# Reordered prologue (input loads, layernorm transposes, first projections, LoRA preparation, weight and stack DMAs) and in-place residual output in a fused attention and gated LoRA kernel

A Trainium2 kernel in raw Bass, reviewed for correctness before it was run.

## The reference

~~~python
import numpy as np
import jax
import jax.numpy as jnp
def _softmax(x, axis=-1):
    return jax.nn.softmax(x, axis=axis)
def _gelu(x):
    return jax.nn.gelu(x, approximate=True)
def _silu(x):
    return jax.nn.silu(x)
def _sigmoid(x):
    return jax.nn.sigmoid(x)
def _layernorm(x, axis=-1, eps=1e-05):
    m = jnp.mean(x, axis=axis, keepdims=True)
    v = jnp.var(x, axis=axis, keepdims=True)
    return (x - m) / jnp.sqrt(v + eps)
def _scatter_add(tgt, idx, src, axis=0):
    return tgt.at[idx].add(src)
def _segment_sum(src, seg, n):
    return jax.ops.segment_sum(src, seg, n)
kernel_name = 'mk_recurrent_d1_jaxref_r8_d2db1f'
def setup_inputs(seed: int=0):
    np.random.seed(seed)
    _w = jnp.asarray
    def _L0_attn_setup():
        import jax, jax.numpy as jnp
        import numpy as np
        import math
        HIDDEN = 512
        NUM_HEADS = 32
        HEAD_DIM = HIDDEN // NUM_HEADS
        SCALE = 1.0 / HEAD_DIM
        def _alibi_slopes(n_heads: int) -> np.ndarray:
            cp2 = 2 ** math.floor(math.log2(n_heads))
            base = 2 ** (-2 ** (-(math.log2(cp2) - 3)))
            slopes = base ** np.arange(1, cp2 + 1, dtype=np.float32)
            if cp2 != n_heads:
                extra_base = 2 ** (-2 ** (-(math.log2(2 * cp2) - 3)))
                n_rem = min(cp2, n_heads - cp2)
                extra = extra_base ** np.arange(1, 1 + 2 * n_rem, 2, dtype=np.float32)
                slopes = np.concatenate([slopes, extra])
            return slopes.astype(np.float32)
        key = jax.random.key(seed)
        k1, k2, k3, k4, k5 = jax.random.split(key, 5)
        B, S = (2, 256)
        return {'hidden_states': jax.random.normal(k1, (B, S, HIDDEN), dtype=jnp.float32), 'w_attn': jax.random.normal(k2, (HIDDEN, 3 * HIDDEN), dtype=jnp.float32) * 0.02, 'b_attn': jnp.zeros((3 * HIDDEN,), dtype=jnp.float32), 'w_proj': jax.random.normal(k3, (HIDDEN, HIDDEN), dtype=jnp.float32) * 0.02, 'b_proj': jnp.zeros((HIDDEN,), dtype=jnp.float32)}
    _L0_attn_in = _L0_attn_setup()
    def _L0_ffn_setup():
        import jax, jax.numpy as jnp
        import numpy as np
        B, T, D_IN, D_OUT = (8, 256, 512, 512)
        N_LORAS, RANK = (16, 32)
        SCALING = 1.0
        key = jax.random.key(seed)
        ks = jax.random.split(key, 8)
        std = 1.0 / D_IN ** 0.5
        x = jax.random.normal(ks[0], (B, T, D_IN), dtype=jnp.float32)
        idx = jax.random.randint(ks[1], (B,), 0, N_LORAS)
        gate = jax.nn.one_hot(idx, N_LORAS, dtype=jnp.float32)
        kernel = jax.random.normal(ks[2], (D_IN, D_OUT), dtype=jnp.float32) * std
        bias = jnp.zeros((D_OUT,), dtype=jnp.float32)
        lora_A = jax.random.normal(ks[3], (N_LORAS, RANK, D_IN), dtype=jnp.float32) * std
        lora_B = jax.random.normal(ks[4], (N_LORAS, D_OUT, RANK), dtype=jnp.float32) * 0.01
        lora_A_shared = jax.random.normal(ks[5], (RANK, D_IN), dtype=jnp.float32) * std
        lora_B_shared = jax.random.normal(ks[6], (D_OUT, RANK), dtype=jnp.float32) * 0.01
        return {'x': x, 'gate': gate, 'kernel': kernel, 'bias': bias, 'lora_A': lora_A, 'lora_B': lora_B, 'lora_A_shared': lora_A_shared, 'lora_B_shared': lora_B_shared}
    _L0_ffn_in = _L0_ffn_setup()
    _d = {'L0_attn_hidden_states': _L0_attn_in['hidden_states'], 'L0_attn_w_attn': _L0_attn_in['w_attn'], 'L0_attn_b_attn': _L0_attn_in['b_attn'], 'L0_attn_w_proj': _L0_attn_in['w_proj'], 'L0_attn_b_proj': _L0_attn_in['b_proj'], 'L0_ffn_gate': _L0_ffn_in['gate'], 'L0_ffn_kernel': _L0_ffn_in['kernel'], 'L0_ffn_bias': _L0_ffn_in['bias'], 'L0_ffn_lora_A': _L0_ffn_in['lora_A'], 'L0_ffn_lora_B': _L0_ffn_in['lora_B'], 'L0_ffn_lora_A_shared': _L0_ffn_in['lora_A_shared'], 'L0_ffn_lora_B_shared': _L0_ffn_in['lora_B_shared']}
    _x0 = _d['L0_attn_hidden_states']
    _d['L0_attn_hidden_states'] = jax.random.normal(jax.random.fold_in(jax.random.key(seed), 1), (2, 1024, 512), dtype=_x0.dtype)
    del _x0
    return _d
def reference(L0_attn_hidden_states, L0_attn_w_attn, L0_attn_b_attn, L0_attn_w_proj, L0_attn_b_proj, L0_ffn_gate, L0_ffn_kernel, L0_ffn_bias, L0_ffn_lora_A, L0_ffn_lora_B, L0_ffn_lora_A_shared, L0_ffn_lora_B_shared):
    def _L0_attn_ref(hidden_states, w_attn, b_attn, w_proj, b_proj):
        import jax, jax.numpy as jnp
        import numpy as np
        import math
        HIDDEN = 512
        NUM_HEADS = 32
        HEAD_DIM = HIDDEN // NUM_HEADS
        SCALE = 1.0 / HEAD_DIM
        def _alibi_slopes(n_heads: int) -> np.ndarray:
            cp2 = 2 ** math.floor(math.log2(n_heads))
            base = 2 ** (-2 ** (-(math.log2(cp2) - 3)))
            slopes = base ** np.arange(1, cp2 + 1, dtype=np.float32)
            if cp2 != n_heads:
                extra_base = 2 ** (-2 ** (-(math.log2(2 * cp2) - 3)))
                n_rem = min(cp2, n_heads - cp2)
                extra = extra_base ** np.arange(1, 1 + 2 * n_rem, 2, dtype=np.float32)
                slopes = np.concatenate([slopes, extra])
            return slopes.astype(np.float32)
        B, S, _ = hidden_states.shape
        H, D = (NUM_HEADS, HEAD_DIM)
        qkv = hidden_states @ w_attn + b_attn
        q, k, v = jnp.split(qkv, 3, axis=-1)
        q = q.reshape(B, S, H, D)
        k = k.reshape(B, S, H, D)
        v = v.reshape(B, S, H, D)
        scores = jnp.einsum('bqhd,bkhd->bhqk', q, k) * SCALE
        slopes = jnp.asarray(_alibi_slopes(H))
        pos = jnp.arange(S)
        rel = pos[None, :] - pos[:, None]
        bias = slopes[:, None, None] * rel[None, :, :]
        causal = rel <= 0
        scores = jnp.where(causal[None, None], scores + bias[None], -jnp.inf)
        attn = jax.nn.softmax(scores, axis=-1)
        out = jnp.einsum('bhqk,bkhd->bqhd', attn, v).reshape(B, S, HIDDEN)
        return out @ w_proj + b_proj
    def _L0_ffn_ref(x, gate, kernel, bias, lora_A, lora_B, lora_A_shared, lora_B_shared):
        import jax, jax.numpy as jnp
        import numpy as np
        B, T, D_IN, D_OUT = (8, 256, 512, 512)
        N_LORAS, RANK = (16, 32)
        SCALING = 1.0
        base_out = jnp.matmul(x, kernel) + bias
        b = gate.shape[0]
        x_flat = x.reshape(b, -1, x.shape[-1])
        A_eff = jnp.einsum('bn,nri->bri', gate, lora_A)
        B_eff = jnp.einsum('bn,nor->bor', gate, lora_B)
        Ax = jnp.einsum('bri,bti->btr', A_eff, x_flat)
        delta_flat = jnp.einsum('bor,btr->bto', B_eff, Ax)
        Ax_s = jnp.einsum('ri,bti->btr', lora_A_shared, x_flat)
        delta_flat = delta_flat + jnp.einsum('or,btr->bto', lora_B_shared, Ax_s)
        delta = delta_flat.reshape(x.shape[:-1] + (kernel.shape[-1],))
        return base_out + (SCALING * delta).astype(base_out.dtype)
    x = L0_attn_hidden_states
    xn = _layernorm(x, axis=-1)
    s = _L0_attn_ref(xn, L0_attn_w_attn, L0_attn_b_attn, L0_attn_w_proj, L0_attn_b_proj)
    g = _silu(_L0_ffn_ref(xn, L0_ffn_gate, L0_ffn_kernel, L0_ffn_bias, L0_ffn_lora_A, L0_ffn_lora_B, L0_ffn_lora_A_shared, L0_ffn_lora_B_shared))
    x = x + s * g
    return x
_drawn_inputs = setup_inputs
def setup_inputs(seed=0):
    import zlib
    import numpy as np
    out = dict(_drawn_inputs(seed))
    spreads = {'L0_attn_b_attn': (0.0, 0.304), 'L0_attn_b_proj': (0.0, 0.1), 'L0_ffn_bias': (0.0, 2.0)}
    factors = {'L0_ffn_gate': 8.0,
     'L0_ffn_lora_A': 8.0,
     'L0_ffn_lora_B': 8.0,
     'L0_ffn_lora_A_shared': 29.329,
     'L0_ffn_lora_B_shared': 29.511,
     'L0_ffn_kernel': 8.0}
    for name, (base, spread) in spreads.items():
        noise = np.random.default_rng([zlib.crc32(name.encode()), seed]).standard_normal(out[name].shape)
        drawn = base * np.exp(spread * noise) if base else spread * noise
        out[name] = jnp.asarray(drawn.astype(out[name].dtype))
    for name, factor in factors.items():
        out[name] = (out[name] * factor).astype(out[name].dtype)
    return out
~~~

## The kernel before

This version passed the check below.

Parts that the change does not touch are left out, as marked.

~~~python
from contextlib import ExitStack
import concourse.bass as bass
from concourse import mybir
F32 = mybir.dt.float32
BF16 = mybir.dt.bfloat16
ALU = mybir.AluOpType
AX = mybir.AxisListType
ACT = mybir.ActivationFunctionType
P = 128
BATCH, SEQ, HID = 2, 1024, 512
TOK = BATCH * SEQ
HEADS = 32
HD = HID // HEADS
KT = HID // P
HG = 4
DT_HEADS = P // HD
DTS = HEADS // DT_HEADS
STEPS = 4
CH = 512
CHUNKS = SEQ // CH
QT = SEQ // P
CT = CH // P
PIECES = 3
PROD = 6 * HD
ALIBI0 = PROD
NEGMAX0 = PROD + PIECES
ROWS_MAX = NEGMAX0
ROWS_ALL = NEGMAX0 + PIECES
Q_PIECES = [0, 0, 0, 1, 1, 2]
K_PIECES = [0, 1, 2, 0, 1, 0]
SCALE = 1.0 / HD
NEG = -3.0e38
EPS = 1e-5
VC = 2 * HD
LORAS, RANK, GROUPS = 16, 32, 8
GTOK = TOK // GROUPS
NR = LORAS * RANK
RC = 2 * RANK
UNITS = [(c, kb) for c in range(CHUNKS) for kb in range(CT * (c + 1))]
NU = len(UNITS)
MAXES = [(h, t, c) for h in range(HG) for t in range(QT) for c in range(t // CT + 1)]
NM = len(MAXES)
PER_UNIT = NM // NU
HALF_U, HALF_M = NU // 2, NM // 2
PER_FFN = 5
FIRST_MAXES = [(0, i) for i in range(NM)] + [(1, i) for i in range(HALF_M)]
NT = TOK // P
NEG_AT = -(-NM // PER_FFN)
FILL = {0: [("qk", 0, 0)], 1: [("qk", 0, 1)], 2: [("qk", 0, 2), ("qk", 0, 3)],
        3: [("qk", 1, 0)], 4: [("qk", 1, 1)], 5: [("qk", 1, 2)], 6: [("qk", 1, 3)],
        7: [("neg",)], 8: [("v", 0)], 9: [("v", 1)], 10: [("v", 2), ("v", 3)]}
LATE = (3, 7, 8)
EMPTY = {3: ("qk", 0), 7: ("qk", 1), 8: ("neg",), 11: ("v",)}
# ... lines 54 to 65 left out
class Plan:
    def __init__(self, u, last):
        after = STEPS - 1 - u if last else STEPS
        self.near, self.far = after >= 1, after >= 2
# ... lines 70 to 81 left out
def attention_and_gate(nc, x, w_qk, w_v, b_qk, b_v, w_proj, b_proj, gate, w_ffn, b_ffn, lora_a, lora_b,
                       lora_as, lora_bs, ident_d, identb_d, mask_d, maskb_d, alibi_d, pick_d, ones_d, out):
    ctx = ExitStack()
    with ctx:
        def sb(name, shape, dt):
            return ctx.enter_context(nc.sbuf_tensor(name, shape, dt))
        def sem(name):
            return ctx.enter_context(nc.semaphore(name))
        sums_d = nc.dram_tensor("sums_d", [HEADS, TOK], F32, kind="Internal").ap()
        inv_d = nc.dram_tensor("inv_d", [HEADS, TOK], F32, kind="Internal").ap()
        g_d = nc.dram_tensor("g_d", [TOK, HID], F32, kind="Internal").ap()
# ... lines 93 to 95 left out
        ks = [sb(f"ks{i}", [P, HG, SEQ], BF16) for i in range(STEPS)]
        va = [sb(f"va{b}", [P, QT, DT_HEADS, VC], F32) for b in range(BATCH)]
        probs = [sb(f"probs{i}", [P, HG, CH], F32) for i in range(3)]
        wqk = [sb(f"wqk{g}", [P, KT, P], F32) for g in range(2)]
        wv = sb("wv", [P, KT, P], F32)
        bqk = [sb(f"bqk{g}", [P, 1], F32) for g in range(2)]
        qk = sb("qk", [P, SEQ], F32)
        pieces = sb("pieces", [P, PIECES, SEQ], BF16)
        raw = [sb(f"raw{c}", [P, CH], F32) for c in range(CHUNKS)]
        mask = sb("mask", [P, CH], F32)
        maskb = sb("maskb", [P, P], BF16)
        ident = sb("ident", [P, P], F32)
        identb = sb("identb", [P, P], BF16)
        junk = sb("junk", [P, 2, CH], BF16)
        tops = sb("tops", [P, CHUNKS, HG * QT], F32)
        top = sb("top", [P, HG * QT], F32)
        toprest = sb("toprest", [P, HG * QT], F32)
        negmax = sb("negmax", [P, PIECES, HG * QT], BF16)
        negmaxT = sb("negmaxT", [PIECES * HG * QT, P], BF16)
        bv = sb("bv", [P, KT], F32)
        stats = sb("stats", [P, 4, 6], F32)
        meanvar = sb("meanvar", [P, 4, 2], F32)
        std = sb("std", [P, 4], F32)
        rstd = sb("rstd", [P, 4], F32)
        small = sb("small", [P, 352], F32)
        las = sb("las", [RANK, HID], F32)
        lbsT = sb("lbsT", [RANK, HID], F32)
        bfb = sb("bfb", [P, HID], F32)
        def pb(name, shape):
            return ctx.enter_context(nc.psum_tensor(name, shape, F32))
        mxp = [pb(f"mxp{i}", [P, CH]) for i in range(2)]
        stp = [pb(f"stp{i}", [P, 2, CH]) for i in range(2)]
        accp = pb("accp", [P, CH])
        miscp = pb("miscp", [P, CH])
        ring = [stp[0][:, 0, :], stp[0][:, 1, :], stp[1][:, 0, :], stp[1][:, 1, :]]
        s_ident = sem("s_ident")
        s_const = sem("s_const")
        s_ones = sem("s_ones")
        s_x = [sem(f"s_x{i}") for i in range(4)]
        s_stats = sem("s_stats")
        s_var = sem("s_var")
        s_std = sem("s_std")
        s_rstd = sem("s_rstd")
        s_xn = sem("s_xn")
        s_xt = sem("s_xt")
        s_xte = sem("s_xte")
        s_lora = sem("s_lora")
        s_gsel = sem("s_gsel")
        s_lp = sem("s_lp")
        s_le = sem("s_le")
        s_bcat = sem("s_bcat")
        s_wf = sem("s_wf")
        s_ax = sem("s_ax")
        s_axe = sem("s_axe")
# ... lines 150 to 172 left out
        s_acc_free = sem("s_acc_free")
        s_raw = [sem(f"s_raw{c}") for c in range(CHUNKS)]
        s_sums = sem("s_sums")
        s_inv = sem("s_inv")
# ... lines 177 to 181 left out
        s_bp = sem("s_bp")
        s_xg = [sem(f"s_xg{i}") for i in range(4)]
        s_op = sem("s_op")
        s_y = sem("s_y")
        s_yg = sem("s_yg")
        s_res = sem("s_res")
        s_out = sem("s_out")
        def f32view(t):
            return t[:, :, :].rearrange("p a b -> p (a b)").bitcast(F32)
        xin = [probs[0], probs[1]]
        la = att[:, 0, :].rearrange("p (k i) -> p k i", k=KT)
        lbr = att[:, 1, :].rearrange("p (c m) -> p c m", c=KT)
        lbT = att[:, 2, :].rearrange("p (c m) -> p c m", c=KT)
        acat = att[:, 3, :].rearrange("p (k g r) -> p k g r", k=KT, g=GROUPS)
        axT = att[:, 0, :]
        va1 = va[1][:, :, :, :].rearrange("p a b c -> p (a b c)")
        gsel = va1[:, 0:KT * GROUPS * RANK]
        beff = va1[:, 1024:1024 + 2 * HID].rearrange("p (a o) -> p a o", a=2)
        bcat = [f32view(t)[0:RC, :].rearrange("p (g o) -> p g o", g=4) for t in (qs[3], ks[3])]
        wf = probs[2]
        lbsr = small[:, 0:128].rearrange("p (c r) -> p c r", c=KT)
        pick = small[:, 128:160]
        gatep = small[:, 160:192]
        gateall = small[:, 192:320]
        z_t = raw
        g_t = [probs[i // 4][:, i % 4, :] for i in range(8)]
        invb = [[f32view(t)[:, j * SEQ:(j + 1) * SEQ] for t in pair for j in range(2)]
                for pair in ((qs[0], ks[0]), (qs[1], ks[1]))]
        wp = f32view(qs[2]).rearrange("p (k o) -> p k o", k=KT)
        va_t = [t[:, :, :, :].rearrange("p a b c -> p (a b c)").rearrange("p (t d) -> p t d", t=4) for t in va]
        xt = [f32view(ks[2]).rearrange("p (t d) -> p t d", t=4), probs[0], probs[1], probs[2]]
        gt = [va_t[0], va_t[1], f32view(ks[3]).rearrange("p (t d) -> p t d", t=4), xnT[:, 0, :].rearrange("p (t d) -> p t d", t=4)]
        y_t = [f32view(qs[3]).rearrange("p (t d) -> p t d", t=4)[:, i, :] for i in range(4)]
        sums = [qk[:, b * 256:(b + 1) * 256] for b in range(BATCH)]
        inv = [qk[:, 512 + b * 256:512 + (b + 1) * 256] for b in range(BATCH)]
        block = ctx.enter_context(nc.Block())
        def dt_of(trip, ahead):
            return trip + ahead // STEPS
        def row(a):
            return bass.AP(tensor=a.tensor, offset=a.offset, ap=[[0, P], [1, HID]])
        @block.sync
        def _(sp):
            def load_x(i):
                sp.dma_start(xin[i % 2][:, :, :],
                             x[i * 4 * P:(i + 1) * 4 * P, :].rearrange("(t p) d -> p t d", p=P)).then_inc(s_x[i], 16)
            def load_wqk(g, dt):
                sp.dma_start(wqk[g][:, :, :], w_qk[bass.ds(dt * 2 + g, 1)].rearrange("g (k p) n -> p (g k) n", p=P))\
                  .then_inc(s_w[g], 16)
                sp.dma_start(bqk[g][:, :], b_qk[bass.ds(dt * 2 + g, 1)].rearrange("g p -> p g"),
                             allow_slow_non_contiguous=True).then_inc(s_w[g], 16)
            def load_wv(dt):
                sp.dma_start(wv[:, :, :], w_v.rearrange("(k p) n -> p k n", p=P)[:, :, bass.ds(dt * P, P)])\
                  .then_inc(s_wv, 16)
            load_x(0)
            sp.dma_start(ident[:, :], ident_d).then_inc(s_ident, 16)
            load_x(1)
            load_wqk(0, 0)
            load_wqk(1, 0)
            load_wv(0)
            for i in range(2, 4):
                sp.wait_ge(s_xt, 4 * (i - 1))
                load_x(i)
                if i == 2:
                    for tile, src in ((pick, pick_d), (gateall, bass.AP(tensor=gate.tensor, offset=gate.offset,
                                                                        ap=[[0, P], [1, GROUPS * LORAS]])),
                                      (la, lora_a.rearrange("n r i -> (n r) i").rearrange("(k p) i -> p k i", p=P)),
                                      (las[:, :], lora_as), (lbsr, lora_bs.rearrange("(c p) r -> p c r", p=P))):
                        sp.dma_start(tile, src).then_inc(s_lora, 16)
                    for c in range(KT):
                        sp.dma_start(lbr.rearrange("p c (n r) -> p c n r", r=RANK)[:, c],
                                     lora_b[:, c * P:(c + 1) * P, :].rearrange("n o r -> o n r")).then_inc(s_lora, 16)
            for t in (*qs, *ks):
                sp.dma_start(t[ALIBI0:ROWS_ALL, :, :], ones_d).then_inc(s_ones, 16)
            for tile, src in ((identb, identb_d), (mask, mask_d), (maskb, maskb_d), (bv, b_v)):
                sp.dma_start(tile[:, :], src).then_inc(s_const, 16)
            sp.dma_start(wf[:, :, :], w_ffn.rearrange("(k p) o -> p k o", p=P)).then_inc(s_wf, 16)
            sp.dma_start(bfb[:, :], row(b_ffn)).then_inc(s_wf, 16)
            pieced = Tally()
            negs = Tally()
            vs = Tally()
            accs = Tally()
            def stack(trip, ahead):
                u = ahead % STEPS
                pieced.add()
                sp.wait_ge(s_hi, pieced.at(trip, STEPS) * CHUNKS)
                sp.wait_ge(s_lo, pieced.at(trip, STEPS))
                for a, (tile, order) in enumerate(((qs[u], Q_PIECES), (ks[u], K_PIECES))):
                    for r, piece in enumerate(order):
                        sp.dma_start(tile[r * HD:(r + 1) * HD, :, :],
                                     pieces[a * 64:(a + 1) * 64, piece, :]).then_inc(s_stack, 16)
                group = 2 * dt_of(trip, ahead) + u % 2
                sp.dma_start(ks[u][ALIBI0:ALIBI0 + PIECES, :, :].rearrange("p h n -> p (h n)"),
                             alibi_d[bass.ds(group, 1)].rearrange("g p n -> (g p) n")).then_inc(s_stack, 16)
            def neg_rows(trip, ahead):
                u = ahead % STEPS
                negs.add()
                sp.wait_ge(s_negT, negs.at(trip, STEPS))
                sp.dma_start(qs[u][NEGMAX0:ROWS_ALL, :, :], negmaxT[:, :]).then_inc(s_negrows, 16)
            def store_raw(trip, u, c):
                accs.add()
                dt = dt_of(trip, u)
                g, b = u % 2, u // 2
                sp.wait_ge(s_acc_free, accs.at(trip, CHUNKS * STEPS) + 1)
                at = b * SEQ + c * CH
                sp.dma_start(att[g * 64:(g + 1) * 64, bass.ds(dt, 1), at:at + CH],
                             raw[c][0:P:2, :]).then_inc(s_raw[c], 16)
                sp.dma_start(sums_d[bass.ds(dt * DT_HEADS + g * HG, HG), at:at + CH],
                             raw[c][1:P:VC, :]).then_inc(s_raw[c], 16)
            sp.wait_ge(s_ones, 16 * 2 * STEPS)
            stack(0, 0)
            stack(0, 1)
            stack(0, 2)
            sp.wait_ge(s_le, 12)
            for g in range(GROUPS):
                sp.dma_start(bcat[g // 4][0:RANK, g % 4, :], beff[(g % 4) * RANK:(g % 4 + 1) * RANK, g // 4, :])\
                  .then_inc(s_bcat, 16)
                sp.dma_start(bcat[g // 4][RANK:RC, g % 4, :], lbsT[:, :]).then_inc(s_bcat, 16)
            neg_rows(0, 0)
            vs.add(2)
            for c in range(CHUNKS):
                sp.sem_inc(s_raw[c], 32)
            def step(trip, u, last):
                plan = Plan(u, last)
                if not last and u < 2:
                    load_wqk(u, dt_of(trip, STEPS))
                if not last and u == 2:
                    sp.wait_ge(s_v, vs.at(trip, STEPS))
                    load_wv(dt_of(trip, STEPS))
                if plan.v:
                    vs.add()
# ... lines 312 to 314 left out
                if plan.qk:
                    stack(trip, u + 3)
            with sp.Fori(0, DTS - 1, 1) as trip:
                for u in range(STEPS):
# ... lines 319 to 321 left out
            for t in (pieced, negs, vs):
                t.n += STEPS * more
            accs.n += CHUNKS * STEPS * more
            def sums_in(b):
                for c in range(CHUNKS):
                    sp.wait_ge(s_raw[c], 32 * (1 + STEPS * (DTS - 1) + 2 * (b + 1)))
                sp.dma_start(sums[b], sums_d[:, b * SEQ:(b + 1) * SEQ].rearrange("h (a n) -> h a n", n=256))\
                  .then_inc(s_sums, 16)
            def inverses(b):
# ... lines 331 to 334 left out
                for dt in range(DTS):
                    src = inv_d[dt * DT_HEADS:(dt + 1) * DT_HEADS, b * SEQ:(b + 1) * SEQ]
                    sp.dma_start(invb[b][dt], bass.AP(tensor=src.tensor, offset=src.offset,
                                                      ap=[[TOK, DT_HEADS], [0, HD], [1, SEQ]])).then_inc(s_invb[b], 16)
            def load_xg(i):
                rows = slice(i * 4 * P, (i + 1) * 4 * P)
                sp.dma_start(xt[i][:, :, :], x[rows, :].rearrange("(t p) d -> p t d", p=P)).then_inc(s_xg[i], 16)
                sp.dma_start(gt[i][:, :, :], g_d[rows, :].rearrange("(t p) d -> p t d", p=P)).then_inc(s_xg[i], 16)
            for u in range(STEPS):
# ... lines 344 to 349 left out
                if u == 2:
                    sp.dma_start(wp, w_proj.rearrange("(k p) o -> p k o", p=P)).then_inc(s_wp, 16)
                    sp.wait_ge(s_z, NT)
                    sp.dma_start(bfb[:, :], row(b_proj)).then_inc(s_bp, 16)
                    for i in range(2):
                        sp.wait_ge(s_gst[i], 16 * 8)
                    sp.dma_start(xt[0][:, :, :], x[0:4 * P, :].rearrange("(t p) d -> p t d", p=P)).then_inc(s_xg[0], 16)
                    sp.dma_start(gt[0][:, :, :], g_d[0:4 * P, :].rearrange("(t p) d -> p t d", p=P)).then_inc(s_xg[0], 16)
            sums_in(1)
            inverses(1)
            for i in range(1, 4):
                load_xg(i)
            for i in range(NT):
                sp.wait_ge(s_res, i + 1)
                sp.dma_start(out[i * P:(i + 1) * P, :], y_t[i % 4]).then_inc(s_out, 16)
                if i % 4 == 3:
                    sp.wait_ge(s_out, 16 * (i + 1))
        @block.tensor
        def _(pe):
            def transposes(i):
                pe.wait_ge(s_xn, i + 1)
                for t in range(4):
                    n = 4 * i + t
                    if n >= 4:
                        pe.wait_ge(s_xte, n - 3)
                    for k in range(KT):
                        m = pe.transpose(ring[n % 4][:, k * P:(k + 1) * P], xin[i % 2][:, t, k * P:(k + 1) * P],
                                         ident[:, :])
                    m.then_inc(s_xt, 1)
            def lora_prep():
                uses = Tally()
                def bank():
                    if uses.n >= 4:
                        pe.wait_ge(s_le, uses.n - 3)
                    uses.add()
                    return ring[(uses.n - 1) % 4]
                pe.wait_ge(s_lora, 16 * 9)
                pe.wait_ge(s_gsel, 2)
                for it in range(KT):
                    b = bank()
                    for k in range(KT):
                        m = pe.matmul(b[:, 0:GROUPS * RANK], la[:, k, it * P:(it + 1) * P],
                                      gsel[:, k * 256:(k + 1) * 256], start=(k == 0), stop=(k == KT - 1))
                    m.then_inc(s_lp, 1)
                b = bank()
                for it in range(KT):
                    m = pe.transpose(b[:, it * RANK:(it + 1) * RANK], las[:, it * P:(it + 1) * P], ident[0:RANK, 0:RANK])
                m.then_inc(s_lp, 1)
                for k in range(KT):
                    b = bank()
                    for c in range(KT):
                        m = pe.transpose(b[:, c * P:(c + 1) * P], lbr[:, c, k * P:(k + 1) * P], ident[:, :])
                    m.then_inc(s_lp, 1)
                b = bank()
                for c in range(KT):
                    m = pe.transpose(b[0:RANK, c * P:(c + 1) * P], lbsr[:, c, :], ident[:, :])
                m.then_inc(s_lp, 1)
                for half in range(2):
                    b = bank()
                    if half == 0:
                        pe.wait_ge(s_le, 4 + 1 + 4)
                    for k in range(KT):
                        m = pe.matmul(b[:, :], gsel[:, k * 256 + half * P:k * 256 + (half + 1) * P], lbT[:, k, :],
                                      start=(k == 0), stop=(k == KT - 1))
                    m.then_inc(s_lp, 1)
# ... lines 415 to 429 left out
            def misc_used(ins, s, tally, rate):
                ins.then_inc(s_misc, 1)
                tally.add()
                held.append((s, tally, rate))
            def qk_part(trip, ahead, c, k):
                u = ahead % STEPS
                g, b = u % 2, u // 2
                if k == 0:
# ... lines 438 to 443 left out
                if k == KT - 1:
                    misc_used(m, s_hi, qks, CHUNKS * STEPS)
            def v_part(trip, b, half, t):
                if t == 0:
                    misc_free(trip)
# ... lines 449 to 455 left out
                if t == 3:
                    misc_used(m, s_v, vs, STEPS)
            def max_part(trip, ahead, i):
                u = ahead % STEPS
                h, t, c = MAXES[i]
# ... lines 461 to 476 left out
            def score_part(trip, u, n, pair):
                c, kb = UNITS[n]
                w = width(n)
                if n == 0 and pair == 0:
                    negrows.add(16)
                    pe.wait_ge(s_negrows, negrows.at(trip, 16 * STEPS))
# ... lines 483 to 493 left out
            def pv_part(trip, u, n):
# ... lines 495 to 499 left out
                if kb == 0:
                    chunks.add()
                    pe.wait_ge(s_acc_free, chunks.at(trip, CHUNKS * STEPS))
                for h in range(HG):
                    m = pe.matmul(accp[VC * h:VC * (h + 1), CH - w:CH], va[b][:, kb, g * HG + h, :],
                                  probs[(exps.n // 2 - 1) % 3][:, h, 0:w], start=(kb == 0),
                                  stop=(n == NU - 1 or UNITS[n + 1][0] != c))
                m.then_inc(s_pv, 1)
            pe.wait_ge(s_ident, 16)
            transposes(0)
            transposes(1)
            pe.wait_ge(s_xte, NT // 2)
            for ahead in range(2):
                for c in range(CHUNKS):
                    for k in range(KT):
                        qk_part(0, ahead, c, k)
            for half in range(2):
                for t in range(4):
                    v_part(0, 0, half, t)
            transposes(2)
            transposes(3)
            pe.wait_ge(s_xte, NT)
            for c in range(CHUNKS):
                for k in range(KT):
                    qk_part(0, 2, c, k)
            lora_prep()
            pe.wait_ge(s_le, 12)
            for i in range(4):
                for j in range(2):
                    g = 2 * i + j
                    for k in range(KT):
                        m = pe.matmul(ring[i][0:RC, j * GTOK:(j + 1) * GTOK], acat[:, k, g, :],
                                      xnT[:, k, g * GTOK:(g + 1) * GTOK], start=(k == 0), stop=(k == KT - 1))
                m.then_inc(s_ax, 1)
            pe.wait_ge(s_const, 16 * 4)
            pe.wait_ge(s_wf, 32)
            pe.wait_ge(s_bcat, 16 * 2 * GROUPS)
            todo = list(FIRST_MAXES)
            for i in range(NT):
                g = i * P // GTOK
                if i == 0:
# ... lines 541 to 543 left out
                for k in range(KT + 1):
                    if k < KT:
                        m = pe.matmul(ring[i % 4], xnT[:, k, i * P:(i + 1) * P], wf[:, k, :], start=(k == 0), stop=False)
                    else:
                        m = pe.matmul(ring[i % 4], axT[0:RC, i * P:(i + 1) * P], bcat[g // 4][:, g % 4, :],
                                      start=False, stop=True)
                    if todo:
# ... lines 551 to 555 left out
            pe.sem_inc(s_pv, 3)
            pe.wait_ge(s_z, NT)
            for pair in range(2):
                score_part(0, 0, 0, pair)
            def fill(trip, u, n, plan):
                for what, *at in FILL.get(n, ()):
                    if what == "qk" and plan.qk:
                        qk_part(trip, u + 3, *at)
                    if what == "neg" and plan.neg:
                        neg_part(trip)
                    if what == "v" and plan.v:
                        v_part(trip, (u // 2 + 1) % 2, u % 2, *at)
            held.append((s_v, vs, STEPS))
            def step(trip, u, last):
                plan = Plan(u, last)
                for n in range(NU):
# ... lines 572 to 608 left out
            for i in range(NT):
                if i % (NT // BATCH) == 0:
                    pe.wait_ge(s_att, DTS * (i // (NT // BATCH) + 1))
                if i >= 4:
                    pe.wait_ge(s_y, i - 3)
# ... lines 614 to 617 left out
        def _(act):
            def roots(i):
                act.wait_ge(s_var, i + 1)
                act.activation(std[:, :], meanvar[:, :, 1], ACT.Sqrt).then_inc(s_std, 1)
            def transposed(i):
                for t in range(4):
                    n = 4 * i + t
                    act.wait_ge(s_xt, n + 1)
                    act.activation(xnT[:, :, n * P:(n + 1) * P], ring[n % 4].rearrange("p (k m) -> p k m", k=KT),
                                   ACT.Copy).then_inc(s_xte, 1)
            miscs = Tally()
            stacked = Tally()
# ... lines 630 to 632 left out
            RM = (CHUNKS + 2) * STEPS
            def misc_full(trip):
                miscs.add()
                act.wait_ge(s_misc, miscs.at(trip, RM))
            def qk_out(trip, ahead, c):
                g = ahead % 2
                if c == 0 and stacked.n:
                    act.wait_ge(s_stack, stacked.at(trip, 16 * 13 * STEPS))
                misc_full(trip)
# ... lines 642 to 644 left out
                if c == 1:
                    stacked.add(16 * 13)
            def v_out(trip, b, half):
                misc_full(trip)
                act.activation(va[b][:, half * 4:(half + 1) * 4, :, :].rearrange("p t h (d e) -> p (t h d) e", e=2)[:, :, 0],
                               miscp[:, :], ACT.Copy).then_inc(s_v, 1)
            def neg_out(trip):
                misc_full(trip)
                if negs.n:
                    act.wait_ge(s_negrows, negs.at(trip, 16 * STEPS))
                act.activation(negmaxT[:, :], miscp[0:PIECES * HG * QT, 0:P], ACT.Copy).then_inc(s_negT, 1)
                negs.add(16)
            roots(0)
            transposed(0)
            roots(1)
            transposed(1)
            roots(2)
            for c in range(CHUNKS):
                qk_out(0, 0, c)
            roots(3)
            for c in range(CHUNKS):
                qk_out(0, 1, c)
            v_out(0, 0, 0)
            v_out(0, 0, 1)
            transposed(2)
            transposed(3)
            for c in range(CHUNKS):
                qk_out(0, 2, c)
            for i in range(4):
                act.wait_ge(s_ax, i + 1)
                act.activation(axT[0:RC, i * CH:(i + 1) * CH], ring[i][0:RC, :], ACT.Copy).then_inc(s_axe, 1)
            for i in range(NT):
                act.wait_ge(s_z, i + 1)
                if i == 8:
                    act.wait_ge(s_gst[0], 16 * 8)
                act.activation(g_t[i % 8], z_t[i % 2][:, :], ACT.Silu).then_inc(s_g, 1)
                act.wait_ge(s_g, i + 1)
# ... lines 682 to 685 left out
            act.sem_inc(s_exp, 2)
            def step(trip, u, last):
                plan = Plan(u, last)
                for n in range(NU):
                    w = width(n)
                    buf = probs[used.n % 3]
                    act.wait_ge(s_pv, used.at(trip, NU * STEPS) + 1)
                    for pair in range(2):
# ... lines 694 to 699 left out
                    what, *at = EMPTY.get(n, ("",))
                    if what == "qk" and plan.qk:
                        qk_out(trip, u + 3, *at)
                    if what == "neg" and plan.neg:
                        neg_out(trip)
                    if what == "v" and plan.v:
                        v_out(trip, (u // 2 + 1) % 2, u % 2)
            with act.Fori(0, DTS - 1, 1) as trip:
                for u in range(STEPS):
# ... lines 709 to 713 left out
            used.n += NU * STEPS * more
            negs.n += 16 * STEPS * more
            for u in range(STEPS):
                step(DTS - 1, u, True)
        @block.vector
        def _(dve):
            for i in range(4):
                dve.wait_ge(s_x[i], 16)
                for t in range(4):
                    dve.bn_stats(stats[:, t, :], xin[i % 2][:, t, :]).then_inc(s_stats, 1)
                dve.wait_ge(s_stats, 5 * i + 4)
                for t in range(4):
                    m = dve.bn_aggr(meanvar[:, t, :], stats[:, t, :])
                m.then_inc(s_stats, 1)
                dve.wait_ge(s_stats, 5 * i + 5)
                dve.tensor_scalar(meanvar[:, :, 1], meanvar[:, :, 1], EPS, None, ALU.add).then_inc(s_var, 1)
                dve.wait_ge(s_std, i + 1)
                dve.reciprocal(rstd[:, :], std[:, :]).then_inc(s_rstd, 1)
                dve.wait_ge(s_rstd, i + 1)
                for t in range(4):
                    m = dve.tensor_scalar(xin[i % 2][:, t, :], xin[i % 2][:, t, :], meanvar[:, t, 0:1], rstd[:, t:t + 1],
                                          ALU.subtract, ALU.mult)
                m.then_inc(s_xn, 1)
                if i == 1:
                    dve.memset(va[0][:, :, :, :].rearrange("p t h (d e) -> p (t h d) e", e=2)[:, :, 1], 1.0)
                    dve.memset(tops[:, :, :], NEG)
            dve.wait_ge(s_lora, 16 * 9)
            for n in range(LORAS):
                k, p0 = n // 4, (n % 4) * RANK
                m = dve.tensor_copy(gatep[p0:p0 + RANK, k * GROUPS:(k + 1) * GROUPS],
                                     gateall[p0:p0 + RANK, n:GROUPS * LORAS:LORAS])
            m.then_inc(s_gsel, 1)
            dve.wait_ge(s_gsel, 1)
            for k in range(KT):
                for b in range(GROUPS):
                    o = k * 256 + b * RANK
                    m = dve.tensor_scalar(gsel[:, o:o + RANK], pick, gatep[:, k * GROUPS + b:k * GROUPS + b + 1],
                                           None, ALU.mult)
            m.then_inc(s_gsel, 1)
            uses = Tally()
            def bank():
                uses.add()
                dve.wait_ge(s_lp, uses.n)
                return ring[(uses.n - 1) % 4]
            for it in range(KT):
                dve.tensor_copy(acat[:, it, :, 0:RANK], bank()[:, 0:256].rearrange("p (g r) -> p g r", g=GROUPS))\
                   .then_inc(s_le, 1)
            b = bank()
            for g in range(GROUPS):
                m = dve.tensor_copy(acat[:, :, g, RANK:RC], b[:, 0:KT * RANK].rearrange("p (k r) -> p k r", k=KT))
            m.then_inc(s_le, 1)
            for k in range(KT):
                dve.tensor_copy(lbT[:, k, :], bank()[:, :]).then_inc(s_le, 1)
            dve.tensor_copy(lbsT[:, :], bank()[0:RANK, :]).then_inc(s_le, 1)
            for half in range(2):
                dve.tensor_copy(beff[:, half, :], bank()[:, :]).then_inc(s_le, 1)
            maxed = Tally()
            links = Tally()
# ... lines 772 to 810 left out
            dve.wait_ge(s_const, 16 * 4)
            dve.wait_ge(s_wf, 32)
            todo = list(FIRST_MAXES)
            for i in range(NT):
# ... lines 815 to 821 left out
                if i >= 2:
                    dve.wait_ge(s_g, i - 1)
                dve.tensor_tensor(z_t[i % 2][:, :], ring[i % 4], bfb[:, :], ALU.add).then_inc(s_z, 1)
                if i == 0:
                    dve.wait_ge(s_bcat, 16 * 2 * GROUPS)
                    dve.memset(va[1][:, :, :, :].rearrange("p t h (d e) -> p (t h d) e", e=2)[:, :, 1], 1.0)
            dve.wait_ge(s_g, NT)
            dve.sem_inc(s_acc_free, 1)
            def step(trip, u, last):
                plan = Plan(u, last)
                for n in range(NU):
                    if n == CT:
                        acc_out(trip, 0)
                    if plan.neg and n == HALF_U:
                        neg_part(trip)
                    for _, i in maxes_of(n, plan.near, plan.far):
                        max_part(trip, i)
                    if last and u == 2 and n == HALF_U:
                        inverse(0)
                    if last and u == 3 and n == CT:
                        normalise(0)
                acc_out(trip, 1)
# ... lines 844 to 862 left out
            rawd.n += 32 * STEPS * more
            for u in range(STEPS):
                step(DTS - 1, u, True)
            inverse(1)
            dve.wait_ge(s_bp, 16)
            for i in range(NT):
                if i == 4:
                    normalise(1)
                dve.wait_ge(s_op, i + 1)
                if i >= 4:
                    dve.wait_ge(s_out, 16 * (i // 4) * 4)
                y = y_t[i % 4]
                dve.tensor_tensor(y, ring[i % 4], bfb[:, :], ALU.add).then_inc(s_y, 1)
                dve.wait_ge(s_y, i + 1)
                dve.wait_ge(s_xg[i // 4], 32)
                dve.tensor_tensor(y, y, gt[i // 4][:, i % 4, :], ALU.mult).then_inc(s_yg, 1)
                dve.wait_ge(s_yg, i + 1)
                dve.tensor_tensor(y, y, xt[i // 4][:, i % 4, :], ALU.add).then_inc(s_res, 1)
        @block.gpsimd
        def _(pool):
            hi = Tally()
            mids = Tally()
            def split(trip):
                hi.add(CHUNKS)
                pool.wait_ge(s_hi, hi.at(trip, CHUNKS * STEPS))
                pool.tensor_tensor(pieces[:, 1, :], qk[:, :], pieces[:, 0, :], ALU.subtract).then_inc(s_mid, 1)
                mids.add()
# ... lines 890 to 896 left out
            with pool.Fori(0, DTS - 1, 1) as trip:
                for u in range(STEPS):
                    split(trip)
            hi.n += CHUNKS * STEPS * (DTS - 2)
            mids.n += STEPS * (DTS - 2)
            split(DTS - 1)
_INS = ["L0_attn_hidden_states", "L0_attn_w_attn", "L0_attn_b_attn", "L0_attn_w_proj", "L0_attn_b_proj",
        "L0_ffn_gate", "L0_ffn_kernel", "L0_ffn_bias", "L0_ffn_lora_A", "L0_ffn_lora_B",
        "L0_ffn_lora_A_shared", "L0_ffn_lora_B_shared"]
def _constants():
# ... lines 907 to 915 left out
    for _ in range(PIECES):
        part = term.astype(bf)
        parts.append(part)
        term = term - part.astype(np.float32)
    alibi = np.stack(parts, 1).reshape(HEADS // HG, HG, PIECES, SEQ).transpose(0, 2, 1, 3)
    pick = np.tile(np.eye(RANK, dtype=np.float32), (P // RANK, 1))
    return {"c_ident": ident, "c_identb": ident.astype(bf), "c_mask": mask, "c_maskb": maskb,
            "c_alibi": np.ascontiguousarray(alibi.reshape(HEADS // HG, PIECES, HG * SEQ)), "c_pick": pick, "c_ones": np.ones((2 * PIECES, HG, SEQ), bf)}
def _by_group(w, b):
    import numpy as np
# ... lines 926 to 931 left out
def kernel(**inputs):
# ... lines 933 to 940 left out
    args = {name: nc.dram_tensor(name, a.shape, mybir.dt.from_np(a.dtype), kind="ExternalInput").ap()
            for name, a in arrays.items()}
    out = nc.dram_tensor("out", [TOK, HID], F32, kind="ExternalOutput").ap()
# ... lines 944 to 950 left out
~~~

## The change

The change shortens the start of the kernel. All four blocks of x get their own landing buffer (`probs[0..2]` and a view of `va[1]`), so no load waits for a transpose. The first block is split so that statistics can start on half of it.
The first q/k and v projections are interleaved with the transposes as their tokens become ready, and the second q/k projection runs inside the LoRA preparation while the vector engine drains banks. The FFN weight load moves behind the transposes that free its buffer, and the `bcat` copies go ahead of the third stack.
At the end, the residual sum is written over the loaded x rows and stored from there, so the vector engine no longer waits for output DMAs.

~~~diff
--- before.py
+++ after.py
@@ -130,9 +130,9 @@
         ring = [stp[0][:, 0, :], stp[0][:, 1, :], stp[1][:, 0, :], stp[1][:, 1, :]]
         s_ident = sem("s_ident")
         s_const = sem("s_const")
         s_ones = sem("s_ones")
-        s_x = [sem(f"s_x{i}") for i in range(4)]
+        s_x = [sem(f"s_x{i}") for i in range(5)]
         s_stats = sem("s_stats")
         s_var = sem("s_var")
         s_std = sem("s_std")
         s_rstd = sem("s_rstd")
@@ -187,9 +187,9 @@
         s_res = sem("s_res")
         s_out = sem("s_out")
         def f32view(t):
             return t[:, :, :].rearrange("p a b -> p (a b)").bitcast(F32)
-        xin = [probs[0], probs[1]]
+        xin = [*probs, va[1][:, :, :, :].rearrange("p a b c -> p (a b c)").rearrange("p (t d) -> p t d", t=4)]
         la = att[:, 0, :].rearrange("p (k i) -> p k i", k=KT)
         lbr = att[:, 1, :].rearrange("p (c m) -> p c m", c=KT)
         lbT = att[:, 2, :].rearrange("p (c m) -> p c m", c=KT)
         acat = att[:, 3, :].rearrange("p (k g r) -> p k g r", k=KT, g=GROUPS)
@@ -220,43 +220,40 @@
         def row(a):
             return bass.AP(tensor=a.tensor, offset=a.offset, ap=[[0, P], [1, HID]])
         @block.sync
         def _(sp):
-            def load_x(i):
-                sp.dma_start(xin[i % 2][:, :, :],
-                             x[i * 4 * P:(i + 1) * 4 * P, :].rearrange("(t p) d -> p t d", p=P)).then_inc(s_x[i], 16)
+            def load_x(i, lo, hi, sem):
+                sp.dma_start(xin[i][:, lo:hi, :],
+                             x[(4 * i + lo) * P:(4 * i + hi) * P, :].rearrange("(t p) d -> p t d", p=P)).then_inc(sem, 16)
             def load_wqk(g, dt):
                 sp.dma_start(wqk[g][:, :, :], w_qk[bass.ds(dt * 2 + g, 1)].rearrange("g (k p) n -> p (g k) n", p=P))\
                   .then_inc(s_w[g], 16)
                 sp.dma_start(bqk[g][:, :], b_qk[bass.ds(dt * 2 + g, 1)].rearrange("g p -> p g"),
                              allow_slow_non_contiguous=True).then_inc(s_w[g], 16)
             def load_wv(dt):
                 sp.dma_start(wv[:, :, :], w_v.rearrange("(k p) n -> p k n", p=P)[:, :, bass.ds(dt * P, P)])\
                   .then_inc(s_wv, 16)
-            load_x(0)
+            load_x(0, 0, 2, s_x[0])
+            load_x(0, 2, 4, s_x[4])
             sp.dma_start(ident[:, :], ident_d).then_inc(s_ident, 16)
-            load_x(1)
             load_wqk(0, 0)
+            load_x(1, 0, 4, s_x[1])
+            load_wv(0)
+            load_x(2, 0, 4, s_x[2])
+            load_x(3, 0, 4, s_x[3])
             load_wqk(1, 0)
-            load_wv(0)
-            for i in range(2, 4):
-                sp.wait_ge(s_xt, 4 * (i - 1))
-                load_x(i)
-                if i == 2:
-                    for tile, src in ((pick, pick_d), (gateall, bass.AP(tensor=gate.tensor, offset=gate.offset,
-                                                                        ap=[[0, P], [1, GROUPS * LORAS]])),
-                                      (la, lora_a.rearrange("n r i -> (n r) i").rearrange("(k p) i -> p k i", p=P)),
-                                      (las[:, :], lora_as), (lbsr, lora_bs.rearrange("(c p) r -> p c r", p=P))):
-                        sp.dma_start(tile, src).then_inc(s_lora, 16)
-                    for c in range(KT):
-                        sp.dma_start(lbr.rearrange("p c (n r) -> p c n r", r=RANK)[:, c],
-                                     lora_b[:, c * P:(c + 1) * P, :].rearrange("n o r -> o n r")).then_inc(s_lora, 16)
+            for tile, src in ((pick, pick_d), (gateall, bass.AP(tensor=gate.tensor, offset=gate.offset,
+                                                                ap=[[0, P], [1, GROUPS * LORAS]])),
+                              (la, lora_a.rearrange("n r i -> (n r) i").rearrange("(k p) i -> p k i", p=P)),
+                              (las[:, :], lora_as), (lbsr, lora_bs.rearrange("(c p) r -> p c r", p=P))):
+                sp.dma_start(tile, src).then_inc(s_lora, 16)
+            for c in range(KT):
+                sp.dma_start(lbr.rearrange("p c (n r) -> p c n r", r=RANK)[:, c],
+                             lora_b[:, c * P:(c + 1) * P, :].rearrange("n o r -> o n r")).then_inc(s_lora, 16)
             for t in (*qs, *ks):
                 sp.dma_start(t[ALIBI0:ROWS_ALL, :, :], ones_d).then_inc(s_ones, 16)
             for tile, src in ((identb, identb_d), (mask, mask_d), (maskb, maskb_d), (bv, b_v)):
                 sp.dma_start(tile[:, :], src).then_inc(s_const, 16)
-            sp.dma_start(wf[:, :, :], w_ffn.rearrange("(k p) o -> p k o", p=P)).then_inc(s_wf, 16)
-            sp.dma_start(bfb[:, :], row(b_ffn)).then_inc(s_wf, 16)
             pieced = Tally()
             negs = Tally()
             vs = Tally()
             accs = Tally()
@@ -288,15 +285,18 @@
                 sp.dma_start(sums_d[bass.ds(dt * DT_HEADS + g * HG, HG), at:at + CH],
                              raw[c][1:P:VC, :]).then_inc(s_raw[c], 16)
             sp.wait_ge(s_ones, 16 * 2 * STEPS)
             stack(0, 0)
+            sp.wait_ge(s_xt, 3 * 4)
+            sp.dma_start(wf[:, :, :], w_ffn.rearrange("(k p) o -> p k o", p=P)).then_inc(s_wf, 16)
+            sp.dma_start(bfb[:, :], row(b_ffn)).then_inc(s_wf, 16)
             stack(0, 1)
-            stack(0, 2)
             sp.wait_ge(s_le, 12)
             for g in range(GROUPS):
                 sp.dma_start(bcat[g // 4][0:RANK, g % 4, :], beff[(g % 4) * RANK:(g % 4 + 1) * RANK, g // 4, :])\
                   .then_inc(s_bcat, 16)
                 sp.dma_start(bcat[g // 4][RANK:RC, g % 4, :], lbsT[:, :]).then_inc(s_bcat, 16)
+            stack(0, 2)
             neg_rows(0, 0)
             vs.add(2)
             for c in range(CHUNKS):
                 sp.sem_inc(s_raw[c], 32)
@@ -360,11 +360,10 @@
             for i in range(1, 4):
                 load_xg(i)
             for i in range(NT):
                 sp.wait_ge(s_res, i + 1)
-                sp.dma_start(out[i * P:(i + 1) * P, :], y_t[i % 4]).then_inc(s_out, 16)
-                if i % 4 == 3:
-                    sp.wait_ge(s_out, 16 * (i + 1))
+                sp.dma_start(out[i * P:(i + 1) * P, :], xt[i // 4][:, i % 4, :]).then_inc(s_out, 16)
+            sp.wait_ge(s_out, 16 * NT)
         @block.tensor
         def _(pe):
             def transposes(i):
                 pe.wait_ge(s_xn, i + 1)
@@ -372,12 +371,12 @@
                     n = 4 * i + t
                     if n >= 4:
                         pe.wait_ge(s_xte, n - 3)
                     for k in range(KT):
-                        m = pe.transpose(ring[n % 4][:, k * P:(k + 1) * P], xin[i % 2][:, t, k * P:(k + 1) * P],
+                        m = pe.transpose(ring[n % 4][:, k * P:(k + 1) * P], xin[i][:, t, k * P:(k + 1) * P],
                                          ident[:, :])
                     m.then_inc(s_xt, 1)
-            def lora_prep():
+            def lora_prep(between):
                 uses = Tally()
                 def bank():
                     if uses.n >= 4:
                         pe.wait_ge(s_le, uses.n - 3)
@@ -390,8 +389,9 @@
                     for k in range(KT):
                         m = pe.matmul(b[:, 0:GROUPS * RANK], la[:, k, it * P:(it + 1) * P],
                                       gsel[:, k * 256:(k + 1) * 256], start=(k == 0), stop=(k == KT - 1))
                     m.then_inc(s_lp, 1)
+                between()
                 b = bank()
                 for it in range(KT):
                     m = pe.transpose(b[:, it * RANK:(it + 1) * RANK], las[:, it * P:(it + 1) * P], ident[0:RANK, 0:RANK])
                 m.then_inc(s_lp, 1)
@@ -505,25 +505,28 @@
                                   probs[(exps.n // 2 - 1) % 3][:, h, 0:w], start=(kb == 0),
                                   stop=(n == NU - 1 or UNITS[n + 1][0] != c))
                 m.then_inc(s_pv, 1)
             pe.wait_ge(s_ident, 16)
-            transposes(0)
-            transposes(1)
-            pe.wait_ge(s_xte, NT // 2)
-            for ahead in range(2):
-                for c in range(CHUNKS):
-                    for k in range(KT):
-                        qk_part(0, ahead, c, k)
-            for half in range(2):
+            def qk_all(ahead, c):
+                for k in range(KT):
+                    qk_part(0, ahead, c, k)
+            def v_all(half):
                 for t in range(4):
                     v_part(0, 0, half, t)
+            transposes(0)
+            pe.wait_ge(s_xte, 4)
+            qk_all(0, 0)
+            transposes(1)
+            pe.wait_ge(s_xte, 8)
+            qk_all(0, 1)
+            v_all(0)
             transposes(2)
+            v_all(1)
             transposes(3)
             pe.wait_ge(s_xte, NT)
+            lora_prep(lambda: (qk_all(1, 0), qk_all(1, 1)))
             for c in range(CHUNKS):
-                for k in range(KT):
-                    qk_part(0, 2, c, k)
-            lora_prep()
+                qk_all(2, c)
             pe.wait_ge(s_le, 12)
             for i in range(4):
                 for j in range(2):
                     g = 2 * i + j
@@ -656,21 +659,20 @@
                 negs.add(16)
             roots(0)
             transposed(0)
             roots(1)
+            qk_out(0, 0, 0)
             transposed(1)
             roots(2)
-            for c in range(CHUNKS):
-                qk_out(0, 0, c)
+            qk_out(0, 0, 1)
+            v_out(0, 0, 0)
             roots(3)
-            for c in range(CHUNKS):
-                qk_out(0, 1, c)
-            v_out(0, 0, 0)
+            transposed(2)
             v_out(0, 0, 1)
-            transposed(2)
             transposed(3)
-            for c in range(CHUNKS):
-                qk_out(0, 2, c)
+            for ahead in range(1, 3):
+                for c in range(CHUNKS):
+                    qk_out(0, ahead, c)
             for i in range(4):
                 act.wait_ge(s_ax, i + 1)
                 act.activation(axT[0:RC, i * CH:(i + 1) * CH], ring[i][0:RC, :], ACT.Copy).then_inc(s_axe, 1)
             for i in range(NT):
@@ -719,9 +721,11 @@
         def _(dve):
             for i in range(4):
                 dve.wait_ge(s_x[i], 16)
                 for t in range(4):
-                    dve.bn_stats(stats[:, t, :], xin[i % 2][:, t, :]).then_inc(s_stats, 1)
+                    if i == 0 and t == 2:
+                        dve.wait_ge(s_x[4], 16)
+                    dve.bn_stats(stats[:, t, :], xin[i][:, t, :]).then_inc(s_stats, 1)
                 dve.wait_ge(s_stats, 5 * i + 4)
                 for t in range(4):
                     m = dve.bn_aggr(meanvar[:, t, :], stats[:, t, :])
                 m.then_inc(s_stats, 1)
@@ -730,15 +734,16 @@
                 dve.wait_ge(s_std, i + 1)
                 dve.reciprocal(rstd[:, :], std[:, :]).then_inc(s_rstd, 1)
                 dve.wait_ge(s_rstd, i + 1)
                 for t in range(4):
-                    m = dve.tensor_scalar(xin[i % 2][:, t, :], xin[i % 2][:, t, :], meanvar[:, t, 0:1], rstd[:, t:t + 1],
+                    m = dve.tensor_scalar(xin[i][:, t, :], xin[i][:, t, :], meanvar[:, t, 0:1], rstd[:, t:t + 1],
                                           ALU.subtract, ALU.mult)
                 m.then_inc(s_xn, 1)
                 if i == 1:
                     dve.memset(va[0][:, :, :, :].rearrange("p t h (d e) -> p (t h d) e", e=2)[:, :, 1], 1.0)
                     dve.memset(tops[:, :, :], NEG)
             dve.wait_ge(s_lora, 16 * 9)
+            dve.wait_ge(s_xt, NT)
             for n in range(LORAS):
                 k, p0 = n // 4, (n % 4) * RANK
                 m = dve.tensor_copy(gatep[p0:p0 + RANK, k * GROUPS:(k + 1) * GROUPS],
                                      gateall[p0:p0 + RANK, n:GROUPS * LORAS:LORAS])
@@ -868,17 +873,15 @@
             for i in range(NT):
                 if i == 4:
                     normalise(1)
                 dve.wait_ge(s_op, i + 1)
-                if i >= 4:
-                    dve.wait_ge(s_out, 16 * (i // 4) * 4)
-                y = y_t[i % 4]
+                y, last = y_t[i % 4], xt[i // 4][:, i % 4, :]
                 dve.tensor_tensor(y, ring[i % 4], bfb[:, :], ALU.add).then_inc(s_y, 1)
                 dve.wait_ge(s_y, i + 1)
                 dve.wait_ge(s_xg[i // 4], 32)
                 dve.tensor_tensor(y, y, gt[i // 4][:, i % 4, :], ALU.mult).then_inc(s_yg, 1)
                 dve.wait_ge(s_yg, i + 1)
-                dve.tensor_tensor(y, y, xt[i // 4][:, i % 4, :], ALU.add).then_inc(s_res, 1)
+                dve.tensor_tensor(last, y, last, ALU.add).then_inc(s_res, 1)
         @block.gpsimd
         def _(pool):
             hi = Tally()
             mids = Tally()
~~~

## The check

The check is the build for the chip, then a run in the instruction-level simulator with its race detector on. The run must end, and the outputs must be finite and agree with the reference within bounds. The ways it can end:

A. it passes
B. a data race: two accesses to the same memory (SBUF, PSUM or DRAM) that nothing orders, a PSUM bank conflict among them
C. a semaphore race: a wait that different increments can meet, or an increment or clear that is not ordered with a wait and can change what the wait sees
D. deadlock or hang: instructions wait on each other for ever, whether the build finds the cycle, the simulator stops, or the run times out
E. NaN or inf turns up in an output or on the way
F. wrong values: finite, but they differ from the reference by more than the check allows
G. a read of memory that was never written or still holds another tile's data, or an access out of bounds
H. the build refuses the kernel: no space, an operand or instruction that the hardware rules do not allow, or a check of the builder such as low-precision accumulation
I. the chip stops the program with an error

## The review, before the run

**Input buffers used twice.** `xin` now aliases `probs[2]` (later `wf`) and `va[1]` (later `gsel`, `beff`).
- The `wf` DMA follows `sp.wait_ge(s_xt, 3 * 4)`. Each `transposes(i)` adds 4, so 12 means blocks 0 to 2 have been read.
- `gsel` is written after `dve.wait_ge(s_xt, NT)`. The count 16 covers block 3, and `beff` comes later still.
- `probs[0]` and `probs[1]` are next written as `g_t` by ScalarE, which by then has waited for `s_xt` 16 in `transposed(3)`.
- The `va[1]` view has 8·8·32 = 2048 floats, which is 4×512.

**Split load.** Tiles 0–1 signal `s_x[0]` and tiles 2–3 signal `s_x[4]`; the vector engine waits for the latter at `t == 2`. The Trainium skill (DMA: Bandwidth & Descriptors) warns about two DMAs in flight on one semaphore. Here each half has its own, and each wait is the full 16.

**Statistics.** Blocks 2 and 3 no longer wait on `s_xt`, so `stats`, `meanvar`, `std` and `rstd` are reused as block 1 already reused them. The `s_stats`, `s_var`, `s_std` and `s_rstd` waits cover this.

**miscp order.** TensorE fills qk(0,0), qk(0,1), v0, v1, qk(1,0), qk(1,1), qk(2,0), qk(2,1). ScalarE empties in exactly that order, 8 each. The closing tallies (6 qk, 2 v) and the last held entry equal the old ones, so the loop inherits the same state.

**Data readiness.** qk(0,0) needs tokens 0–511, and `s_xte` 4 is waited for. qk(0,1) and both v halves follow `s_xte` 8. qk(2) reads batch 1 after `s_xte` 16. `v_out(0, 0, 0)` still follows the `va[0]` memset, because `roots(2)` needs `s_var` 3, which VectorE raises after it.

**Ring banks.** Transposes keep `s_xte >= n - 3`. `lora_prep` starts after `s_xte` 16, and its fifth bank waits for `s_le` 1. The inserted projections use only `miscp`, a separate bank.

**Deadlock.**
- `qk_out(0,1,0)` waits for `s_stack` 208, from `stack(0, 0)`, which needs `s_hi` 2 and `s_lo` 1, both from qk(0).
- `qk_out(0,2,0)` needs 416, from `stack(0, 1)`. SP reaches it after `s_xt` 12, with `s_hi` 4 and `s_lo` 2.
- SP then waits for `s_le` 12, which depends only on `lora_prep`, ahead of qk(2) on TensorE.
- `stack(0, 2)` needs `s_hi` 6 and `s_lo` 3. qk(2) precedes TensorE's `s_bcat` wait, and `bcat` does not need `stack(0, 2)`.
- VectorE's wait for `s_xt` 16 comes after its last `s_xn`. No cycle appears.

**s_stack ambiguity.** `stack(0, 1)` needs `s_hi` 4, which ScalarE gives only after 208; `stack(0, 2)` likewise follows 416. A wait cannot be met by a later stack.

**Prefetch of wqk.** Step 0 reloads `wqk[0]`. `stack(0, 2)` still precedes it on SP, and its `s_hi` 6 shows qk(2) has finished.

**Early LoRA loads.** They land in `att`, `small` and `las`, which nothing visible used earlier. All nine are waited for with `16 * 9`.

**Output.** `last = xt[i // 4][:, i % 4, :]` is read after `s_xg` 32, written exactly in place, and stored after `s_res`. No later load targets `xt`. `y_t` is now touched only by VectorE: its reuse four tiles later comes after several `s_y` and `s_yg` waits, so dropping the `s_out` wait is sound. SP ends with `sp.wait_ge(s_out, 16 * NT)`. Row mapping and arithmetic are unchanged.

**Build.** One more semaphore and no new SBUF or PSUM. All vector operands in the changed lines start at partition 0.

**Least trust:** the reordered `miscp` handshake together with `s_stack`, since `misc_free`, the body of `qk_out` and the Pool split are partly out of view. The visible counts close it.

Chances: A 91%, B 3%, C 1%, D 2%, E 0.5%, F 1%, G 0.5%, H 0.8%, I 0.2%.
Forecast: A.

## The result

The version passed the check.

## An earlier try

An earlier version of this change failed with a data race:

~~~text
PsumBankConflict: PSUM bank conflict (core 0): PE WRITE(stp0) and the earlier Activation READ(stp0) both use PSUM bank 2, partitions 0-31, and nothing orders them: the earlier instruction is Activation instruction #23 and engine PE is only synchronized with Activation instructions through #21. Two engines may not access one 2048-byte PSUM bank within the same 32-partition quadrant at the same time, reads included and whether or not their bytes overlap (here partitions 0-127 on Activation and 0-127 on PE): the bank is one single-ported RAM per partition and the hardware does not arbitrate. On trn2 the NEFF runs to completion and NRT reports TRAINIUM_NC_ERROR_TYPE_PSUM_COLLISION (NRT_EXEC_COMPLETED_WITH_ERR, code 1004), a colliding read can return corrupted data and a colliding Activation or DVE write is mostly dropped; measured for every pairing of a PE write, an Activation read or write and a DVE read or write in one block, clean across quadrants and across banks. Order the two with a semaphore wait, or put them on different banks. (neuron-cc's scheduler fences such pairs, in a pass concourse does not run; Tile serializes the accesses to each PSUM bank.)
[cut]
~~~

From that version to this one:

~~~diff
--- before.py
+++ after.py
@@ -516,20 +516,20 @@
             pe.wait_ge(s_xte, 4)
             qk_all(0, 0)
             transposes(1)
             pe.wait_ge(s_xte, 8)
             qk_all(0, 1)
             v_all(0)
             transposes(2)
             v_all(1)
             transposes(3)
+            pe.wait_ge(s_xte, NT)
             lora_prep(lambda: (qk_all(1, 0), qk_all(1, 1)))
-            pe.wait_ge(s_xte, NT)
             for c in range(CHUNKS):
                 qk_all(2, c)
             pe.wait_ge(s_le, 12)
             for i in range(4):
                 for j in range(2):
                     g = 2 * i + j
                     for k in range(KT):
                         m = pe.matmul(ring[i][0:RC, j * GTOK:(j + 1) * GTOK], acat[:, k, g, :],
                                       xnT[:, k, g * GTOK:(g + 1) * GTOK], start=(k == 0), stop=(k == KT - 1))
~~~

## Which parts matter

Each of these was run through the same check:

- the change without its part at lines 224 to 258 (from `def load_x(i):`) of the kernel before: deadlocked ("DeadlockException: Deadlock detected! / simulate(): machine quiescent with 70 timeline(s) still parked — deadlock: /   core 0 I-3904: parked on SemWait { wait: SyncWait { sync_type: semaphore, id: 109, ant_name: Some("s_var"), wait_mode: sem_ge_imm, wait_value: Some(1), wait_reg: None }, receive_overhead_ns: 8 }")
- the change without its part at lines 292 to 366 (from `stack(0, 1)`) of the kernel before: deadlocked ("DeadlockException: Deadlock detected! / simulate(): machine quiescent with 7 timeline(s) still parked — deadlock: /   core 0 I-148: parked on SemWait { wait: SyncWait { sync_type: semaphore, id: 143, ant_name: Some("s_negT"), wait_mode: sem_ge_imm, wait_value: Some(1), wait_reg: None }, receive_overhead_ns: 0 }")
- the change without its part at lines 741 to 880 (from `for n in range(LORAS):`) of the kernel before: failed with a data race ("RaceCondition: Single-core race (core 0) / WRITE(va1) without proper synchronization with prior op READ(va1) which is PE instruction #89, but this WRITE is only synchronized with PE instructions through #56. / Prior Instruction I-643 :  PE Matmult wait:S[s_xte]>=9 out=[dt.float32@stp0_set:[[1024, 128], [1, 128]]] in=[dt.float32@ident_set:[[128, 128], [1, 128]], dt.float32@va1_set:[[2048, 128], [1, 128]]] start_tensor_calc=True stop_tensor_calc=True is_transpose=True tile_size=(128, 128) tile_position=(0, 0) ")

## Why

**Ring banks, transposes to `lora_prep`.** This is the place the earlier try decides. `transposes` guards each tile with `pe.wait_ge(s_xte, n - 3)`, so the last one, n = 15, proves only 12 evacuations, tiles 0 to 11. The first four calls of `bank()` in `lora_prep` wait for nothing, because of `if uses.n >= 4:`. `s_gsel` 2 does not help: VectorE gets there from `s_xt`, which says TensorE has written the banks, not that ScalarE has read them.

In the earlier try `pe.wait_ge(s_xte, NT)` stood after `lora_prep`, and the tool reported a PE write of `stp0` against an Activation read. The gap between Activation #21 and #23 fits ScalarE's order: tile 11, `v_out(0, 0, 1)`, tile 12. Tile 12 sits in `ring[0]`, which is also the first bank `lora_prep` takes. Placing the wait one line earlier covers all four open banks.

**`va[1]` as landing buffer and then `gsel`.** `dve.wait_ge(s_xt, NT)` orders the write of `gsel` behind the last transpose of block 3. The run without that part raced on `va1`. The reader it names carries `S[s_xte]>=9`, so n − 3 = 9 and n = 12, the first tile of block 3.

The numbers close too, taking 4 matmuls per `qk_all` and 16 per `v_all`, whose bodies are partly out of view. Two transpose blocks, two `qk_all` and one `v_all` make 16 + 4 + 16 + 4 + 16 = 56. `transposes(2)` and `v_all(1)` bring 88, so #89 is the first transpose of tile 12. VectorE's knowledge through #56 came by way of `roots(3)`, which ScalarE runs after `v_out(0, 0, 0)`.

The wait makes no cycle, because TensorE issues `transposes(3)` before `pe.wait_ge(s_gsel, 2)`. Had `lora_prep` gone ahead of `transposes(3)`, each engine would wait for the other (not run).

**`probs[2]` as landing buffer and then `wf`.** `sp.wait_ge(s_xt, 3 * 4)` means blocks 0 to 2 are read. A count of 8 would let `wf` land on block 2 (not run).

**Split first load.** The load part and the `s_x[4]` wait must travel together. With the old loads, VectorE stops at `dve.wait_ge(s_x[4], 16)`, which precedes its first `s_var` increment. ScalarE's `roots(0)` then parks on `s_var` 1, as printed. That run shows a missing partner, not a delicate order.

**SP order.** In the run without the SP part, `wf` and `bfb` are never loaded. The printed wait, `s_negT` 1, is that of `neg_rows(0, 0)`. In SP's order `stack(0, 2)` and `sp.wait_ge(s_le, 12)` come before it, so both had been passed. The old stack order is therefore not what stopped it. By reading, TensorE and VectorE hold at their `s_wf` 32 waits, so `s_z` never rises and ScalarE never reaches the negated maxima. Only one of the seven parked timelines is printed.

**`miscp`.** TensorE fills and ScalarE empties in one order: qk(0) twice, v twice, qk(1) twice, qk(2) twice. `qk_out(0, 1, 0)` needs `s_stack` 208 from `stack(0, 0)`, and `qk_out(0, 2, 0)` needs 416 from `stack(0, 1)`. Neither stack stands behind SP's `s_le` wait.

**Output.** VectorE reads `last` after `s_xg` 32 and rewrites it in place. SP stores it after `s_res`, and nothing reloads `xt`. `y_t` is no longer a DMA source, so its old `s_out` wait has no job.

**Not settled.** No run isolates the output half: both runs that lacked a side of it stopped earlier. No run takes the `miscp` reorder apart either; the full pass supports it, and the run without the SP part got past `stack(0, 2)`, whose `s_hi` 6 needs all six q/k uses.

## On a chip

The pass shows ordering and values in the simulator, not whether the start became shorter; nothing shown measures that on a chip. The fault of the earlier try would not have stopped a chip: the Trainium skill (PSUM — Partial Sum Buffer) says a collision lets the run finish with status 1004 and corrupts colliding reads.

## The review in hindsight

The forecast A was right. The steps that decided it are confirmed by the runs: "`lora_prep` starts after `s_xte` 16" is exactly the order the earlier try lacked, and "`gsel` is written after `dve.wait_ge(s_xt, NT)`" is the line whose absence raced.

One real weakness is the ranking. The review put least trust in the `miscp` handshake and gave the ring banks three sentences, without saying that the first four `bank()` calls are unguarded and that the transposes' own waits stop at 12. That wait was the only thing protecting four banks, so it deserved the worked numbers.

The deadlock list was sound, and the claim that no cycle runs through `stack(0, 2)` agrees with the run in which SP got past it in the old order.

## What to carry to other kernels

When a block of work is moved next to another user of the same PSUM ring, check the first uses of the ring: a helper that starts counting from zero skips its waits, so the caller must prove that all earlier readers are done. A lagged wait such as `n - 3` leaves the last few slots open. When a buffer gains an earlier life as a landing area, find its next writer and give that engine a wait on the last reader. When a load is split or moved, carry its semaphore's increments and waits together.
